# A change to a kernel

A Trainium2 kernel in raw Bass. Each change is traced through the code before it is run; then its result is given, and at the end why.

## The inputs

From the reference program:

~~~python
kernel_name = 'mk_adaln_attn_ffn_d1_seqx_r8_685fd6'
~~~

The reference program's inputs, by name, type and shape:

~~~text
x: float32 [128, 32, 256]
cond_2048: float32 [128, 256]
L0_cond_W_ih: float32 [256, 768]
L0_cond_W_hh: float32 [256, 768]
L0_cond_b_ih: float32 [768]
L0_cond_b_hh: float32 [768]
L0_attn_Wq: float32 [256, 256]
L0_attn_bq: float32 [256]
L0_attn_Wk: float32 [256, 256]
L0_attn_bk: float32 [256]
L0_attn_Wv: float32 [256, 256]
L0_attn_bv: float32 [256]
L0_attn_Wo: float32 [256, 256]
L0_attn_bo: float32 [256]
L0_cond2_coupling: float32 [256, 256]
L0_cond2_bias: float32 [256]
L0_ffn_w_gate: float32 [832, 256]
L0_ffn_w_up: float32 [832, 256]
L0_ffn_w_down: float32 [256, 832]
~~~

## The kernel

This version passes the check below. Parts that the changes do not touch are left out, as marked.

~~~python
from contextlib import ExitStack
import concourse.bass as bass
from concourse import mybir
F32 = mybir.dt.float32
BF16 = mybir.dt.bfloat16
ALU = mybir.AluOpType
ACT = mybir.ActivationFunctionType
X = mybir.AxisListType.X
T = 32
B = 128
NI = 832
NK = 7
DT = 0.01
EPSILON = 0.08
ALPHA = 0.7
BETA = 0.8
CLAMP = 20.0
MAGIC = 12582912.0
TINY = 1e-5
class Engine:
    def __init__(self, name, sem):
        self.name, self.sem, self.count, self.todo, self.seen = name, sem, 0, [], {}
    def __call__(self, make, *waits, inc=True):
        need = []
        for w in waits:
            if w is not None and self.seen.get(id(w[0]), 0) < w[1]:
                self.seen[id(w[0])] = w[1]
# ... lines 28 to 32 left out
    def run(self, eng):
        for make, need, inc in self.todo:
            for sem, value in need:
                eng.wait_ge(sem, value)
            ins = make(eng)
            if inc:
                ins.then_inc(self.sem, 1)
def build(nc, xT, condT, wih, whh, bih, bhh, wq, wk, wv, wo, bqkvo, coupT, cbias, wgT, wuT, wdT, out):
# ... lines 41 to 43 left out
    A = K1 * BETA
    SH = ALPHA / BETA
    with ExitStack() as ctx:
        def sb(name, shape, dt=F32):
            return ctx.enter_context(nc.sbuf_tensor(name, shape, dt))
        def sem(name):
            return ctx.enter_context(nc.semaphore(name))
        PS = ctx.enter_context(nc.psum_tensor("PS", [128, 8, 512], F32))
        x_s = sb("x_s", [128, 2, T * B])
        h_s = sb("h_s", [128, 2, T * B])
        q_s = sb("q_s", [128, 2, T * B])
        k_s = sb("k_s", [128, 2, T * B])
        x1n = k_s[:, :, :].rearrange("p c n -> p (c n)").rearrange("p (t d) -> p t d", d=256)
        cond = sb("cond", [128, 2, B])
        wrk = sb("wrk", [128, 4864])
        coup = sb("coup", [128, 2, 256])
        wo_s = sb("wo_s", [128, 2, 256])
        wqkv = sb("wqkv", [128, 3, 2, 256])
        bi = sb("bi", [128, 6])
        bh = sb("bh", [128, 6])
        bg = sb("bg", [128, 6])
        ba = sb("ba", [128, 4, 2])
        cb = sb("cb", [128, 2])
        ident = sb("ident", [128, 128])
        identb = sb("identb", [128, 128], BF16)
        ones = sb("ones", [128, 128])
        wg_q = sb("wg_q", [128, 2, NI], BF16)
        wu_q = sb("wu_q", [128, 2, NI], BF16)
        wd_q = sb("wd_q", [128, NK, 256], BF16)
        wsum = sb("wsum", [128, 4])
        wmean = sb("wmean", [128, 4])
        wscale = sb("wscale", [128, 4])
        big = sb("big", [128, 9216])
        s_pe, s_act, s_dve, s_pool = sem("s_pe"), sem("s_act"), sem("s_dve"), sem("s_pool")
        PE, AC, DV, PO = (Engine("tensor", s_pe), Engine("scalar", s_act),
                          Engine("vector", s_dve), Engine("gpsimd", s_pool))
        SP = Engine("sync", None)
        dma_sems = []
        def load(dst, src, *waits):
            s = sem(f"ld{len(dma_sems)}")
            dma_sems.append(s)
            SP(lambda e: e.dma_start(dst, src).then_inc(s, 16), *waits, inc=False)
            return (s, 16)
        kp = lambda d: d.rearrange("(k p) n -> p k n", p=128)
        xv = xT.rearrange("(k p) t b -> p k t b", p=128)
        whh_s = wrk[:, 0:1536].rearrange("p (k n) -> p k n", k=2)
        wih_s = wrk[:, 1536:3072].rearrange("p (k n) -> p k n", k=2)
        l_wih = load(wih_s, kp(wih))
        l_x = []
        def load_x(n):
            dst = x_s[:, :, n * 512:(n + 1) * 512].rearrange("p k (t b) -> p k t b", b=B)
            l_x.append([load(dst[:, k], xv[:, k, 4 * n:4 * n + 4, :]) for k in range(2)])
        load_x(0)
        l_bi, l_bh = load(bi[:, :], bih), load(bh[:, :], bhh)
        l_whh = load(whh_s, kp(whh))
        l_cond = load(cond[:, :, :], kp(condT))
        l_ba = load(ba[:, :, :], bqkvo)
        l_wqkv = [load(wqkv[:, i], kp(w)) for i, w in enumerate((wq, wk, wv))]
        load_x(1)
        wstage = wrk[:, 3072:3072 + 2 * NI]
        l_wg = load(wstage.rearrange("p (k n) -> p k n", k=2), kp(wgT))
        for n in range(2, 8):
            load_x(n)
        l_wo = load(wo_s[:, :, :], kp(wo))
        l_coup = load(coup[:, :, :], kp(coupT))
        l_cb = load(cb[:, :], cbias)
        t_o = PO(lambda e: e.memset(ones[:, :], 1.0))
        t_i = PO(lambda e: e.memset(ident[:, :], 0.0))
        t_id = PO(lambda e: e.affine_select(out=ident[:, :], in_=ident[:, :], compare_op=ALU.not_equal, fill=1.0,
                                            base=0, pattern=[[-1, 128]], channel_multiplier=1), t_i)
        t_idb = PO(lambda e: e.tensor_copy(identb[:, :], ident[:, :]), t_id)
        t_bg = DV(lambda e: e.tensor_tensor(bg[:, 0:4], bi[:, 0:4], bh[:, 0:4], ALU.add), l_bi, l_bh)
        t_bg = DV(lambda e: e.tensor_copy(bg[:, 4:6], bi[:, 4:6]), l_bi)
        def quantise(i, src, dst, loaded, size):
            t = DV(lambda e: e.tensor_reduce(wsum[:, i:i + 1], src, X, ALU.add, apply_absolute_value=True), loaded)
            t = PE(lambda e: e.matmul(PS[:, 7, i:i + 1], ones[:, :], wsum[:, i:i + 1], start=True, stop=True), t, t_o)
            t = DV(lambda e: e.tensor_scalar(wmean[:, i:i + 1], PS[:, 7, i:i + 1], 1.0 / size, TINY,
                                             ALU.mult, ALU.max), t)
            t = DV(lambda e: e.reciprocal(wscale[:, i:i + 1], wmean[:, i:i + 1]), t)
            t2 = DV(lambda e: e.tensor_scalar(dst, src, wscale[:, i:i + 1], 0.5, ALU.mult, ALU.is_gt), t)
            t1 = DV(lambda e: e.tensor_scalar(src, src, wscale[:, i:i + 1], -0.5, ALU.mult, ALU.is_lt), t2)
            return DV(lambda e: e.tensor_tensor(dst, dst, src, ALU.subtract), t1)
        gi = big[:, 0:6144].rearrange("p (r m n) -> p r m n", r=2, m=6)
        g_ar, g_r, g_u, g_v, g_n, g_az, g_z, g_o, g_zh, g_a, g_h0, g_h1 = (
            big[:, 6144 + 256 * i:6144 + 256 * (i + 1)] for i in range(12))
        bulk_free = [None] * 4
        bulk_n = [0]
        def bulk(weight, moving, evacuate, *waits):
            slot = bulk_n[0] % 4
            bulk_n[0] += 1
            bank = 3 + slot
            for k in range(2):
                t = PE(lambda e, k=k: e.matmul(PS[:, bank, :], weight(k), moving(k), start=k == 0, stop=k == 1),
                       bulk_free[slot], *waits, inc=k == 1)
            def later():
                bulk_free[slot] = evacuate(PS[:, bank, :], t)
                return bulk_free[slot]
            return later
        t_gi = {}
        gi_read = [None, None]
        def gi_unit(n, m):
            later = bulk(lambda k: wih_s[:, k, m * 128:(m + 1) * 128], lambda k: x_s[:, k, n * 512:(n + 1) * 512],
                           lambda p, t: AC(lambda e: e.activation(gi[:, n % 2, m, :], p, ACT.Identity,
                                                                  bias=bg[:, m:m + 1]), t, t_bg, gi_read[n % 2]),
                           l_wih, *l_x[n])
            def evac():
                t_gi[n] = later()
            return evac
        t_h = {}
        def qk_unit(n, i):
            w, m = divmod(i, 2)
            dst = (q_s, k_s)[w][:, m, :].rearrange("p (b t) -> p b t", t=T)[:, :, 4 * n:4 * n + 4]
            return bulk(lambda k: wqkv[:, w, k, m * 128:(m + 1) * 128], lambda k: hb[:, k, :, 4 * n:4 * n + 4],
                        lambda p, t: AC(lambda e: e.activation(dst, p.rearrange("p (b t) -> p b t", t=4),
                                                               ACT.Identity, bias=ba[:, w, m:m + 1]), t, l_ba),
                        l_wqkv[w], t_h[4 * n + 3])
        for m in range(6):
            gi_unit(0, m)()
        hprev = lambda k: cond[:, k, :]
        hfull = cond[:, :, :]
        tk_prev = t_wz = None
        hb = h_s[:, :, :].rearrange("p k (b t) -> p k b t", t=T)
        t_hp = l_cond
        t_ar = t_az = t_u = None
        PR, PN, PZ = PS[:, 0, 0:256], PS[:, 1, 0:256], PS[:, 2, 0:256]
        two = lambda a: a.rearrange("p (m n) -> p m n", m=2)
        t_oz = None
        fill = []
        t_qk = None
        for t in range(T):
            n, col = t // 4, (t % 4) * B
            gis = gi[:, n % 2, :, col:col + B]
            tk = {}
            for name, bank, m0, free in (("r", 0, 0, t_ar), ("n", 1, 4, t_u), ("z", 2, 2, t_az)):
                for m in range(2):
                    for k in range(2):
                        tk[name] = PE(lambda e, bank=bank, m=m, m0=m0, k=k, hp=hprev: e.matmul(
                            PS[:, bank, m * 128:(m + 1) * 128], whh_s[:, k, (m0 + m) * 128:(m0 + m + 1) * 128],
                            hp(k), start=k == 0, stop=k == 1), free, t_hp, l_whh, inc=(m, k) == (1, 1))
            if t % 4 == 0:
                fill = [(gi_unit, n + 1, m) for m in range(6)] if n < 7 else []
                if n > 0:
                    fill = [f for i in range(4) for f in fill[i * 3 // 2:(i + 1) * 3 // 2] + [(qk_unit, n - 1, i)]]
            share = -(-len(fill) // (4 - t % 4))
            evacs = [f(*a) for f, *a in fill[:share]]
            fill = fill[share:]
            t_ar = DV(lambda e, g=gis: e.tensor_tensor(two(g_ar), two(PR), g[:, 0:2], ALU.add), tk["r"], t_gi[n])
            t_r = AC(lambda e: e.activation(g_r, g_ar, ACT.Sigmoid), t_ar)
# ... lines 192 to 195 left out
            t_v = DV(lambda e, g=gis: e.tensor_tensor(two(g_v), two(g_u), g[:, 4:6], ALU.add), t_u)
            t_n = AC(lambda e: e.activation(g_n, g_v, ACT.Tanh), t_v)
# ... lines 198 to 202 left out
            t_a = DV(lambda e: e.tensor_tensor(g_a, g_n, g_o, ALU.mult), t_n, t_oz)
            hnew = two((g_h0, g_h1)[t % 2])
            t_hp = DV(lambda e, hn=hnew: e.tensor_tensor(hn, two(g_a), two(g_zh), ALU.add), t_a, t_zh,
# ... lines 206 to 208 left out
            hprev = lambda k, hn=hnew: hn[:, k]
# ... lines 210 to 212 left out
            if t == 4:
                t_wg = quantise(0, wstage, wg_q[:, :, :].rearrange("p k n -> p (k n)"),
                                l_wg, NI * 256)
                l_wu = load(wstage.rearrange("p (k n) -> p k n", k=2), kp(wuT), t_wg)
            if t == 8:
                t_wu = quantise(1, wstage, wu_q[:, :, :].rearrange("p k n -> p (k n)"),
                                l_wu, NI * 256)
            if t == 8:
                wdst = wrk[:, 3072:3072 + 1792]
                t_wz = DV(lambda e: e.memset(wrk[64:128, 3072 + 1536:3072 + 1792], 0.0), t_wu)
                wdv = wdst.rearrange("p (k n) -> p k n", k=NK)
                l_wd = [load(wdv[:, 0:6], wdT[0:768, :].rearrange("(k p) n -> p k n", p=128), t_wu),
                        load(wdv[0:64, 6], wdT[768:832, :], t_wu)]
            if t == 13:
                DV(lambda e: e.tensor_scalar(wsum[:, 3:4], wsum[:, 0:1], 1.0, None, ALU.mult), t_wz, l_wd[0], l_wd[1])
                t_wd = quantise(2, wdst, wd_q[:, :, :].rearrange("p k n -> p (k n)"), l_wd[0], NI * 256)
        for i in range(4):
            t_qk = qk_unit(7, i)()
        Vs = [big[:, 1024 * r:1024 * (r + 1)].rearrange("p (g n) -> p g n", g=4) for r in range(2)]
        PT = [big[:, 2048 + 2048 * r:4096 + 2048 * r].rearrange("p (u n) -> p u n", u=16) for r in range(2)]
# ... lines 233 to 235 left out
        t_old = [t_hp, gi_read[0], gi_read[1], t_oz, t_h[T - 1]]
# ... lines 237 to 241 left out
        a_S, a_V, a_Vp, a_sc, a_sm, a_e, a_p, a_PT, a_pv, a_F, a_o = ({} for _ in range(11))
        def unit(g, hd):
            return (hd % 2) * 8 + g * 2 + hd // 2
        def a_scores(i):
            for g in range(4):
                for hd in range(4):
                    a, kk, cc, u = 64 * (hd % 2), hd // 2, (4 * i + g) * 128, unit(g, hd)
                    a_S[i] = PE(lambda e, a=a, kk=kk, cc=cc, u=u: e.matmul(
                        PS[:, u // 4, u % 4 * 128:(u % 4 + 1) * 128], q_s[a:a + 64, kk, cc:cc + 128],
                        k_s[a:a + 64, kk, cc:cc + 128], start=True, stop=True),
                        t_qk, t_az, bulk_free[0], a_sc.get(i - 1), inc=hd == 3 and g == 3)
        def a_values(i, hf):
            for g in (2 * hf, 2 * hf + 1):
                for k in range(2):
                    r = PE(lambda e, k=k, g=g: e.matmul(
                        PS[:, 4, (g % 2) * 256:(g % 2) * 256 + 256], h_s[:, k, (4 * i + g) * 128:(4 * i + g + 1) * 128],
                        wqkv[:, 2, k, :], start=k == 0, stop=k == 1), a_V.get("free"), t_h[T - 1], bulk_free[1],
                        l_wqkv[2], inc=k == 1)
            a_Vp[i, hf] = r
        def a_keep_values(i, hf):
            a_V["free"] = a_V[i] = AC(lambda e: e.activation(
                Vs[i % 2][:, 2 * hf:2 * hf + 2, :].rearrange("p g n -> p (g n)"), PS[:, 4, :], ACT.Copy),
                a_Vp[i, hf], a_pv.get(i - 2), *t_old)
        def a_keep_scores(i):
            for r in quads:
                a_sc[i] = AC(lambda e, r=r: e.activation(Sc[r], banks[r, :, r], ACT.Copy, scale=0.5),
                             a_S[i], a_sm.get(i - 1), *t_old)
        def a_maximum(i):
            r = DV(lambda e: e.tensor_reduce(mx, Sc, X, ALU.max), a_sc[i], *t_old)
            a_sm[i] = DV(lambda e: e.tensor_tensor(Sm, Sc, bc(mx), ALU.subtract), r, a_e.get(i - 1))
        def a_exp(i):
            a_e[i] = AC(lambda e: e.activation(Ee, Sm, ACT.Exp), a_sm[i], a_p.get(i - 1))
        def a_normal(i):
            r = DV(lambda e: e.tensor_reduce(sm, Ee, X, ALU.add), a_e[i])
            r = DV(lambda e: e.reciprocal(ri, sm), r)
            a_p[i] = DV(lambda e: e.tensor_tensor(Pn, Ee, bc(ri), ALU.mult), r)
        def a_turn(i):
            for r in quads:
                a_PT[i] = DV(lambda e, r=r: e.transpose(PT[i % 2][r, :, r], Pn[r, :, :]), a_p[i], t_zero[i % 2],
                             a_pv.get(i - 2))
        def a_feats(i):
            for g in range(4):
                for hd in range(4):
                    a, off = 64 * (hd % 2), ((g % 2) * 2 + hd // 2) * 128
                    a_pv[i] = PE(lambda e, a=a, g=g, hd=hd, off=off: e.matmul(
                        PS[a:a + 64, 5 + g // 2, off:off + 128], Vs[i % 2][:, g, hd * 64:(hd + 1) * 64],
                        PT[i % 2][:, unit(g, hd), :], start=True, stop=True),
                        a_PT[i], a_V[i], a_F.get(i - 1), bulk_free[2], bulk_free[3], inc=hd == 3 and g == 3)
        def a_keep_feats(i):
            for kk in range(2):
                a_F[i] = AC(lambda e, kk=kk: e.activation(
                    q_s[:, kk, i * 512:(i + 1) * 512].rearrange("p (g n) -> p g n", g=4), feats[:, :, kk, :],
                    ACT.Identity, bias=ba[:, 2, kk:kk + 1]), a_pv[i], a_S[i])
        def a_project(i, m):
            for k in range(2):
                r = PE(lambda e, k=k: e.matmul(
                    PS[:, 7, :], wo_s[:, k, m * 128:(m + 1) * 128], q_s[:, k, i * 512:(i + 1) * 512],
                    start=k == 0, stop=k == 1), a_F[i], a_o.get("free"), l_wo, t_wd, inc=k == 1)
            a_o[i, m] = r
        def a_add(i, m):
            xd = x_s[:, m, :].rearrange("p (t b) -> p t b", b=B)[:, :, 16 * i:16 * i + 16]
            a_o["free"] = DV(lambda e: e.scalar_tensor_tensor(
                xd, PS[:, 7, :].rearrange("p (b t) -> p t b", t=T), ba[:, 3, m:m + 1], xd,
                ALU.add, ALU.add), a_o[i, m])
        for i in range(10):
# ... lines 307 to 312 left out
            if now:
# ... lines 314 to 318 left out
                a_keep_values(i, 1)
# ... lines 320 to 331 left out
        t_x1 = a_o["free"]
        t_cb = DV(lambda e: e.tensor_scalar(cb[:, :], cb[:, :], SH, None, ALU.subtract), l_cb)
        x1_bank, x1_done, t_dd = {}, {}, {}
        def x1_turn(n):
            bank = 2 + n % 4
            for j in range(4):
                r = PE(lambda e, j=j: e.transpose(
                    PS[:, bank, j * 128:(j + 1) * 128], x_s[:, j % 2, (2 * n + j // 2) * B:(2 * n + j // 2 + 1) * B],
                    ident[:, :]), t_x1, x1_bank.get(n % 4), t_id, a_sc[7], a_V[7], a_F[7], inc=j == 3)
            x1_done[n] = r
        def x1_keep(n):
            bank = 2 + n % 4
            dst = x1n[:, 2 * n:2 * n + 2, :].rearrange("p t d -> p (t d)")
            x1_bank[n % 4] = AC(lambda e: e.activation(dst, PS[:, bank, :], ACT.Copy), x1_done[n], a_S[7])
        def drive(n):
            for k in range(2):
                t_dd[n] = AC(lambda e, k=k: e.activation(
                    x_s[:, k, n * 512:(n + 1) * 512], x_s[:, k, n * 512:(n + 1) * 512], ACT.Identity,
                    bias=cb[:, k:k + 1]), t_cb, x1_done[2 * n + 1])
# ... lines 351 to 353 left out
        for n in (0, 1):
            x1_keep(n)
        def PQ(make, *waits):
            return PO(make, *waits, (s_pool, PO.count))
        pos = [0]
        h_all = h_s[:, :, :].rearrange("p k n -> p (k n)")
        def take(n):
            if pos[0] < 8192 < pos[0] + n:
                pos[0] = 8192
            a, at = (h_all, pos[0]) if pos[0] < 8192 else (big, pos[0] - 8192)
            pos[0] += n
            return a[:, at:at + n]
# ... lines 366 to 371 left out
        G = [take(256) for _ in range(2)]
# ... lines 373 to 388 left out
        assert pos[0] <= 8192 + 9216
# ... lines 390 to 393 left out
        t_old = (s_act, AC.count)
        t_mag = DV(lambda e: e.memset(mag, MAGIC), t_old, (s_pe, PE.count))
        for dst, f in ((cA, c), (cB, 2 * c), (cC, c / 3)):
            t_cp = DV(lambda e, dst=dst, f=f: e.tensor_scalar(dst, coup[:, :, :], f, None, ALU.mult), l_coup, t_mag)
# ... lines 398 to 404 left out
        L = {}
        F = [{} for _ in range(T)]
        def scales(src, base, w0, n, ready, keep):
            col = lambda i, n=1: sm_[:, base + i:base + i + n]
            t = {}
            def biggest():
                t[0] = DV(lambda e: e.tensor_reduce(col(0), src, X, ALU.max, apply_absolute_value=True), ready())
            def inverse():
                t[1] = DV(lambda e: e.tensor_scalar(col(0), col(0), TINY, 1.0 / 127.0, ALU.max, ALU.mult), t[0])
            def scale():
                t[2] = DV(lambda e: e.reciprocal(col(1), col(0)), t[1])
            def factors():
                t[3] = DV(lambda e: e.tensor_scalar(col(2, n), wmean[:, w0:w0 + n], col(0), None, ALU.mult), t[1])
                keep(t[0], t[2], t[3])
# ... lines 419 to 423 left out
        def f_turn_q(t):
            for k in range(2):
                r = PE(lambda e, k=k: e.transpose(pq[:, k * 128:(k + 1) * 128], qn[t % 3][:, k * 128:(k + 1) * 128],
                                                  ident[:, :]), F[t]["q"], L.get("qf"), L.get("qiT"), inc=k == 1)
            L["b6"] = L["qn", t % 3] = r
        def f_scale_q(t):
            def keep(read, s1, d1):
                F[t]["s1"], F[t]["d1"] = s1, d1
            b6 = L["b6"]
            parts = scales(pq, 4 * (t % 4), 0, 2, lambda: b6, keep)
            def biggest():
                parts[0]()
                L["sc"] = (s_dve, DV.count)
            return [biggest] + parts[1:]
        def f_mult_q(t):
            L["qf"] = F[t]["qf"] = AC(lambda e: e.activation(
                qf, pq, ACT.Identity, scale=sm_[:, 4 * (t % 4) + 1:4 * (t % 4) + 2], bias=mag[:, 0:1]),
                F[t]["s1"], t_mag, L.get("qi"), L["b6"])
        def f_round_q(t):
            L["qi"] = F[t]["qi"] = DV(lambda e: e.tensor_scalar(qi, qf, MAGIC, None, ALU.subtract), F[t]["qf"],
                                      L.get("qiTp"))
        def f_turn_qi(t):
            for k in range(2):
                r = PE(lambda e, k=k: e.transpose(pqi[:, k * 128:(k + 1) * 128], qi[:, k * 128:(k + 1) * 128],
                                                  identb[:, :]), F[t]["qi"], L["qf"], L["sc"], t_idb, inc=k == 1)
            L["b6"] = L["qiTp"] = r
        def f_keep_qi(t):
            L["qiT"] = F[t]["qiT"] = AC(lambda e: e.activation(
                qiT[t % 2], pqi.rearrange("p (k n) -> p k n", k=2), ACT.Copy), L["b6"], L.get("sc"),
                L.get(("up", t % 2)))
        def f_gate(t):
            for s in range(2):
                for k in range(2):
                    r = PE(lambda e, s=s, k=k: e.matmul(pg[:, s], qiT[t % 2][:, k, :],
                                                        wg_q[:, k, s * 416:(s + 1) * 416],
                                                        start=k == 0, stop=k == 1),
                           F[t]["qiT"], L.get("sg"), x1_bank[0], x1_bank[1], inc=(s, k) == (1, 1))
            F[t]["g"] = r
        def f_silu(t):
            L["sg"] = F[t]["sg"] = AC(lambda e: e.activation(
                half(sg), pg, ACT.Silu, scale=sm_[:, 4 * (t % 4) + 2:4 * (t % 4) + 3]), F[t]["g"], F[t]["d1"],
                L.get("hN"))
        def f_up(t):
            for s in range(2):
                for k in range(2):
                    r = PE(lambda e, s=s, k=k: e.matmul(pu[:, s], qiT[t % 2][:, k, :],
                                                        wu_q[:, k, s * 416:(s + 1) * 416],
                                                        start=k == 0, stop=k == 1),
                           F[t]["qiT"], L.get("hN"), x1_bank[2], x1_bank[3], inc=(s, k) == (1, 1))
            F[t]["u"] = L["up", t % 2] = r
        def f_mult_h(t):
            L["hN"] = F[t]["hN"] = DV(lambda e: e.scalar_tensor_tensor(
                half(hN), pu, sm_[:, 4 * (t % 4) + 3:4 * (t % 4) + 4], half(sg), ALU.mult, ALU.mult),
                F[t]["u"], F[t]["sg"], L.get("hf"))
        def f_scale_h(t):
            def keep(read, s2, d2):
                F[t]["s2"], F[t]["d2"] = s2, d2
            return scales(hN, 16 + 4 * (t % 4), 2, 1, lambda: F[t]["hN"], keep)
        def f_mult_hs(t):
            L["hf"] = F[t]["hf"] = AC(lambda e: e.activation(
                hf, hN, ACT.Identity, scale=sm_[:, 17 + 4 * (t % 4):18 + 4 * (t % 4)], bias=mag[:, 0:1]),
                F[t]["s2"], L.get("hq"))
        def f_round_h(t):
            L["hq"] = F[t]["hq"] = AC(lambda e: e.activation(hq, hf, ACT.Copy, bias=-MAGIC), F[t]["hf"],
                                      L.get("hqTp"))
        def f_turn_h(t):
            for k in range(NK):
                n = min(128, NI - k * 128)
                r = PE(lambda e, k=k, n=n: e.transpose(ph[0:n, k * 128:(k + 1) * 128], hq[:, k * 128:k * 128 + n],
                                                       identb[:, :]), F[t]["hq"], L.get("o"), inc=k == NK - 1)
            F[t]["hqTp"] = L["hqTp"] = r
        def f_keep_h(t):
            AC(lambda e: e.activation(hqT[:, 0:6, :], ph[:, 0:768].rearrange("p (k n) -> p k n", k=6), ACT.Copy),
               F[t]["hqTp"], L.get("down"))
            F[t]["hqT"] = AC(lambda e: e.activation(hqT[0:64, 6, :], ph[0:64, 768:896], ACT.Copy))
        def f_down(t):
            for k in range(NK):
                n = min(128, NI - k * 128)
                r = PE(lambda e, k=k, n=n: e.matmul(po, hqT[0:n, k, :], wd_q[0:n, k, :],
                                                    start=k == 0, stop=k == NK - 1), F[t]["hqT"], inc=k == NK - 1)
            F[t]["down"] = L["down"] = r
        def f_out(t):
            o = ob[t % 2]
            L["o"] = DV(lambda e: e.scalar_tensor_tensor(o, po, sm_[:, 18 + 4 * (t % 4):19 + 4 * (t % 4)],
                                                         x1n[:, t, :], ALU.mult, ALU.add),
                        F[t]["down"], F[t]["d2"], L.get(("out", t % 2)))
            SP(lambda e: e.dma_start(out[:, t, :], o).then_inc(s_out[t % 2], 16), L["o"], inc=False)
            L["out", t % 2] = (s_out[t % 2], 16 * (t // 2 + 1))
        s_out = [sem("s_out0"), sem("s_out1")]
        PLAN = {"v": {1: f_scale_q, 4: f_round_q, 10: f_mult_h, 11: f_scale_h, 17: f_out},
                "a": {2: f_mult_q, 6: f_keep_qi, 8: f_silu, 12: f_mult_hs, 13: f_round_h, 15: f_keep_h},
                "p": {0: f_turn_q, 5: f_turn_qi, 7: f_gate, 9: f_up, 14: f_turn_h, 16: f_down}}
        def fillers(engine, slot, among=()):
            mine = []
            for k in sorted(PLAN[engine], reverse=True):
# ... lines 519 to 530 left out
        R = {}
        for t in range(T):
# ... lines 533 to 535 left out
            for s in range(4):
# ... lines 537 to 545 left out
                V = {}
                def stt(name, out, x, f, y, *waits, op=ALU.mult, then=ALU.add):
                    def go():
                        V[name] = DV(lambda e: e.scalar_tensor_tensor(out, x, f, y, op, then),
                                     *[w() if callable(w) else w for w in waits])
                    return go
                sub = 3.0 if s < 3 else 3.0 + 3.0 / c
# ... lines 553 to 562 left out
                    def clip_p(px=px):
                        V["p"] = DV(lambda e: e.tensor_scalar(px, pz, CLAMP - SH, -CLAMP - SH, ALU.min, ALU.max),
                                    R["qp", (t - 1) % 3], V["pz"])
# ... lines 566 to 577 left out
                else:
                    bases = [("Z", Z, t_Z), ("q3", qs[1], t_q3)]
                def add(m, i, n, w, x, *waits):
                    return PE(lambda e: e.matmul(PS[:, m, 0:128], w, x[:, 0:128], start=i == 0, stop=i == n - 1),
                              *waits, ps_read[m] if i == 0 else None, inc=i == n - 1)
                cm = lambda a, m: a[:, m * 128:(m + 1) * 128]
                n = 2 + len(bases)
# ... lines 585 to 618 left out
                if s == 1:
                    t_q3 = nt[1]
                def linear(dst, x, f, y, *waits):
                    r = PQ(lambda e: e.tensor_scalar(s3, x, f, 0.0, ALU.mult, ALU.add), *waits)
                    return r, PQ(lambda e: e.tensor_tensor(dst, s3, y, ALU.add))
                if s == 0:
# ... lines 625 to 652 left out
        for slot in range(4 * T, 4 * T + 18):
            for engine in "vap":
                fillers(engine, slot)
        SP(lambda e: e.wait_ge(s_out[0], 16 * 16), inc=False)
        SP(lambda e: e.wait_ge(s_out[1], 16 * 16), inc=False)
        block = ctx.enter_context(nc.Block())
        for E in (PE, AC, DV, PO, SP):
            def body(eng, E=E):
                E.run(eng)
            {"tensor": block.tensor, "scalar": block.scalar, "vector": block.vector, "gpsimd": block.gpsimd,
             "sync": block.sync}[E.name](body)
def kernel(x, cond_2048, L0_cond_W_ih, L0_cond_W_hh, L0_cond_b_ih, L0_cond_b_hh, L0_attn_Wq, L0_attn_bq,
# ... lines 665 to 670 left out
    def cols(b):
        return np.asarray(b).reshape(-1, 128).T
# ... lines 673 to 685 left out
    args = [nc.dram_tensor(k, v.shape, mb.dt.from_np(v.dtype), kind="ExternalInput").ap() for k, v in arrays.items()]
    out = nc.dram_tensor("out", (128, 32, 256), mb.dt.float32, kind="ExternalOutput").ap()
# ... lines 688 to 691 left out
~~~

## The check

Each version is built for the chip and then run in the instruction-level simulator with its race detector on. The run must end, and the outputs must be finite and agree with the reference within bounds. A version can fail by a data race, a semaphore race, a deadlock, NaN or inf, wrong values, a read of memory that it has not written, or a refusal by the build. The simulator fills memory that was never written with NaN and refuses most reads of bytes that still belong to an earlier tile. The race detector takes semaphore waits and drains, with what follows from them, as order. Queue order serves between TensorE's matmuls and transposes, except in the row-tile case below; on another engine it does not order a compute instruction's write after an earlier compute instruction's read, whatever the distance. It also counts as data races, when nothing orders them, two engines on one PSUM bank and 32-partition quadrant, reads included; two matmuls from different row tiles of one tiling mode into one bank and quadrant; and two Pool instructions in which different Q7 cores both read or both write the same 16 partitions, the cores being counted from each operand's start partition. A wait on an engine's compute instruction covers its earlier compute instructions. Most reads of SBUF or PSUM bytes last written under another tensor's name are refused, padding included.

## Change 1, to the kernel above

~~~diff
--- before.py
+++ after.py
@@ -3,6 +3,7 @@
 from concourse import mybir
 F32 = mybir.dt.float32
 BF16 = mybir.dt.bfloat16
+F32R = mybir.dt.float32r
 ALU = mybir.AluOpType
 ACT = mybir.ActivationFunctionType
 X = mybir.AxisListType.X
@@ -55,10 +56,9 @@
         k_s = sb("k_s", [128, 2, T * B])
         x1n = k_s[:, :, :].rearrange("p c n -> p (c n)").rearrange("p (t d) -> p t d", d=256)
         cond = sb("cond", [128, 2, B])
-        wrk = sb("wrk", [128, 4864])
-        coup = sb("coup", [128, 2, 256])
-        wo_s = sb("wo_s", [128, 2, 256])
-        wqkv = sb("wqkv", [128, 3, 2, 256])
+        wrk = sb("wrk", [128, 1536])
+        wv_s = sb("wv_s", [128, 2, 256])
+        part = sb("part", [128, 9216])
         bi = sb("bi", [128, 6])
         bh = sb("bh", [128, 6])
         bg = sb("bg", [128, 6])
@@ -67,13 +67,10 @@
         ident = sb("ident", [128, 128])
         identb = sb("identb", [128, 128], BF16)
         ones = sb("ones", [128, 128])
-        wg_q = sb("wg_q", [128, 2, NI], BF16)
-        wu_q = sb("wu_q", [128, 2, NI], BF16)
-        wd_q = sb("wd_q", [128, NK, 256], BF16)
         wsum = sb("wsum", [128, 4])
         wmean = sb("wmean", [128, 4])
         wscale = sb("wscale", [128, 4])
-        big = sb("big", [128, 9216])
+        big = sb("big", [128, 8256])
         s_pe, s_act, s_dve, s_pool = sem("s_pe"), sem("s_act"), sem("s_dve"), sem("s_pool")
         PE, AC, DV, PO = (Engine("tensor", s_pe), Engine("scalar", s_act),
                           Engine("vector", s_dve), Engine("gpsimd", s_pool))
@@ -86,27 +83,33 @@
             return (s, 16)
         kp = lambda d: d.rearrange("(k p) n -> p k n", p=128)
         xv = xT.rearrange("(k p) t b -> p k t b", p=128)
-        whh_s = wrk[:, 0:1536].rearrange("p (k n) -> p k n", k=2)
-        wih_s = wrk[:, 1536:3072].rearrange("p (k n) -> p k n", k=2)
+        halves = lambda a: a.rearrange("p (k n) -> p k n", k=2)
+        whh_s = halves(wrk[:, :])
+        wih_s = halves(k_s[:, 0, 0:1536])
+        wqk_s = k_s[:, 1, 0:1024].rearrange("p (w k n) -> p w k n", w=2, k=2)
         l_wih = load(wih_s, kp(wih))
         l_x = []
-        def load_x(n):
+        def load_x(n, *waits):
             dst = x_s[:, :, n * 512:(n + 1) * 512].rearrange("p k (t b) -> p k t b", b=B)
-            l_x.append([load(dst[:, k], xv[:, k, 4 * n:4 * n + 4, :]) for k in range(2)])
-        load_x(0)
+            return [load(dst[:, k], xv[:, k, 4 * n:4 * n + 4, :], *waits) for k in range(2)]
+        l_x.append(load_x(0))
         l_bi, l_bh = load(bi[:, :], bih), load(bh[:, :], bhh)
         l_whh = load(whh_s, kp(whh))
         l_cond = load(cond[:, :, :], kp(condT))
         l_ba = load(ba[:, :, :], bqkvo)
-        l_wqkv = [load(wqkv[:, i], kp(w)) for i, w in enumerate((wq, wk, wv))]
-        load_x(1)
-        wstage = wrk[:, 3072:3072 + 2 * NI]
-        l_wg = load(wstage.rearrange("p (k n) -> p k n", k=2), kp(wgT))
+        l_wqk = [load(wqk_s[:, i], kp(w)) for i, w in enumerate((wq, wk))]
+        l_wv = load(wv_s[:, :, :], kp(wv))
+        l_x.append(load_x(1))
         for n in range(2, 8):
-            load_x(n)
-        l_wo = load(wo_s[:, :, :], kp(wo))
-        l_coup = load(coup[:, :, :], kp(coupT))
+            l_x.append(load_x(n))
         l_cb = load(cb[:, :], cbias)
+        raw = lambda a: a.bitcast(F32R)
+        wo_s = halves(wrk[:, 832:1344])
+        coup = halves(h_s[:, 0, 832:1344])
+        wg_q = halves(wrk[:, 0:832].bitcast(BF16))
+        wu_q = halves(h_s[:, 0, 0:832].bitcast(BF16))
+        wd_q = h_s[:, 0, 1344:2240].bitcast(BF16).rearrange("p (k n) -> p k n", k=NK)
+        stages = [k_s[:, 0, 0:1792], k_s[:, 1, 0:1792], h_s[:, 1, 0:1792]]
         t_o = PO(lambda e: e.memset(ones[:, :], 1.0))
         t_i = PO(lambda e: e.memset(ident[:, :], 0.0))
         t_id = PO(lambda e: e.affine_select(out=ident[:, :], in_=ident[:, :], compare_op=ALU.not_equal, fill=1.0,
@@ -114,51 +117,95 @@
         t_idb = PO(lambda e: e.tensor_copy(identb[:, :], ident[:, :]), t_id)
         t_bg = DV(lambda e: e.tensor_tensor(bg[:, 0:4], bi[:, 0:4], bh[:, 0:4], ALU.add), l_bi, l_bh)
         t_bg = DV(lambda e: e.tensor_copy(bg[:, 4:6], bi[:, 4:6]), l_bi)
-        def quantise(i, src, dst, loaded, size):
-            t = DV(lambda e: e.tensor_reduce(wsum[:, i:i + 1], src, X, ALU.add, apply_absolute_value=True), loaded)
-            t = PE(lambda e: e.matmul(PS[:, 7, i:i + 1], ones[:, :], wsum[:, i:i + 1], start=True, stop=True), t, t_o)
-            t = DV(lambda e: e.tensor_scalar(wmean[:, i:i + 1], PS[:, 7, i:i + 1], 1.0 / size, TINY,
-                                             ALU.mult, ALU.max), t)
-            t = DV(lambda e: e.reciprocal(wscale[:, i:i + 1], wmean[:, i:i + 1]), t)
-            t2 = DV(lambda e: e.tensor_scalar(dst, src, wscale[:, i:i + 1], 0.5, ALU.mult, ALU.is_gt), t)
-            t1 = DV(lambda e: e.tensor_scalar(src, src, wscale[:, i:i + 1], -0.5, ALU.mult, ALU.is_lt), t2)
-            return DV(lambda e: e.tensor_tensor(dst, dst, src, ALU.subtract), t1)
-        gi = big[:, 0:6144].rearrange("p (r m n) -> p r m n", r=2, m=6)
-        g_ar, g_r, g_u, g_v, g_n, g_az, g_z, g_o, g_zh, g_a, g_h0, g_h1 = (
-            big[:, 6144 + 256 * i:6144 + 256 * (i + 1)] for i in range(12))
+        a_o = {}
+        def quantise(i, src, dst, free, *loaded):
+            t = {}
+            def mean():
+                r = DV(lambda e: e.tensor_reduce(wsum[:, i:i + 1], src, X, ALU.add, apply_absolute_value=True),
+                       *loaded)
+                t[0] = PE(lambda e: e.matmul(PS[:, 7, i:i + 1], ones[:, :], wsum[:, i:i + 1], start=True, stop=True),
+                          r, t_o, a_o.get("free"))
+                a_o["free"] = t[0]
+            def scale():
+                a_o["free"] = r = DV(lambda e: e.tensor_scalar(wmean[:, i:i + 1], PS[:, 7, i:i + 1],
+                                                               1.0 / (NI * 256), TINY, ALU.mult, ALU.max), t[0])
+                r = DV(lambda e: e.reciprocal(wscale[:, i:i + 1], wmean[:, i:i + 1]), r)
+                t[1] = DV(lambda e: e.tensor_scalar(dst, src, wscale[:, i:i + 1], 0.5, ALU.mult, ALU.is_gt), r, free())
+            def lower():
+                t[2] = DV(lambda e: e.tensor_scalar(src, src, wscale[:, i:i + 1], -0.5, ALU.mult, ALU.is_lt), t[1])
+            def difference():
+                t_wq[i] = DV(lambda e: e.tensor_tensor(dst, dst, src, ALU.subtract), t[2])
+            return [mean, scale, lower, difference]
+        t_wq = {}
+        gi = big[:, 0:3072].rearrange("p (r m n) -> p r m n", r=2, m=6)
+        g_r, g_u, g_az, g_z, g_o, g_zh, g_h0, g_h1 = (
+            big[:, 3072 + 256 * i:3328 + 256 * i] for i in range(8))
+        wih_hi, wih_lo = (halves(part[:, 1536 * i:1536 * (i + 1)]) for i in range(2))
+        wqk_hi, wqk_lo = (part[:, 3072 + 1024 * i:4096 + 1024 * i].rearrange("p (w k n) -> p w k n", w=2, k=2)
+                          for i in range(2))
+        x_hi, x_lo = ([halves(part[:, at + 512 * r:at + 512 * (r + 1)]) for r in range(2)] for at in (5120, 6144))
+        h_hi, h_lo = ([halves(part[:, at + 512 * r:at + 512 * (r + 1)]) for r in range(2)] for at in (7168, 8192))
         bulk_free = [None] * 4
         bulk_n = [0]
-        def bulk(weight, moving, evacuate, *waits):
+        def bulk(passes, n, evacuate, *waits):
             slot = bulk_n[0] % 4
             bulk_n[0] += 1
-            bank = 3 + slot
-            for k in range(2):
-                t = PE(lambda e, k=k: e.matmul(PS[:, bank, :], weight(k), moving(k), start=k == 0, stop=k == 1),
-                       bulk_free[slot], *waits, inc=k == 1)
+            p = PS[:, 3 + slot, 0:n]
+            for i, (weight, moving) in enumerate(passes):
+                t = PE(lambda e, i=i, w=weight, x=moving: e.matmul(p, w, x, start=i == 0, stop=i == len(passes) - 1),
+                       bulk_free[slot], *waits, inc=i == len(passes) - 1)
             def later():
-                bulk_free[slot] = evacuate(PS[:, bank, :], t)
+                bulk_free[slot] = evacuate(p, t)
                 return bulk_free[slot]
-            return later
-        t_gi = {}
+            return later, t
+        t_gi, t_xs, x_read = {}, {}, {}
         gi_read = [None, None]
+        def split_x(n, c0, size, hi_engine, lo_engine):
+            xs = x_s[:, :, n * 256 + c0:n * 256 + c0 + size]
+            hi, lo = (a[n % 2][:, :, c0:c0 + size] for a in (x_hi, x_lo))
+            if hi_engine is AC:
+                r = AC(lambda e: e.activation(raw(hi), xs, ACT.Copy), *l_x[n // 2], x_read.get(n - 2))
+            else:
+                r = hi_engine(lambda e: e.tensor_copy(raw(hi), xs), *l_x[n // 2], x_read.get(n - 2))
+            t_xs[n] = lo_engine(lambda e: e.tensor_tensor(raw(lo), xs, hi, ALU.subtract), r)
         def gi_unit(n, m):
-            later = bulk(lambda k: wih_s[:, k, m * 128:(m + 1) * 128], lambda k: x_s[:, k, n * 512:(n + 1) * 512],
-                           lambda p, t: AC(lambda e: e.activation(gi[:, n % 2, m, :], p, ACT.Identity,
-                                                                  bias=bg[:, m:m + 1]), t, t_bg, gi_read[n % 2]),
-                           l_wih, *l_x[n])
+            ms, ns = slice(m * 128, (m + 1) * 128), slice(n * 256, (n + 1) * 256)
+            if n == 0:
+                passes = [(wih_s[:, k, ms], x_s[:, k, ns]) for k in range(2)]
+                waits = [l_wih, *l_x[0]]
+            else:
+                passes = [(raw(w[:, k, ms]), raw(x[:, k, :])) for k in range(2)
+                          for w, x in ((wih_lo, x_hi[n % 2]), (wih_hi, x_lo[n % 2]), (wih_hi, x_hi[n % 2]))]
+                waits = [t_wih, t_xs[n]]
+            later, x_read[n] = bulk(passes, 256,
+                                    lambda p, t: AC(lambda e: e.activation(gi[:, n % 2, m, :], p, ACT.Identity,
+                                                                           bias=bg[:, m:m + 1]),
+                                                    t, t_bg, gi_read[n % 2]), *waits)
             def evac():
                 t_gi[n] = later()
             return evac
         t_h = {}
-        def qk_unit(n, i):
+        h_read = {}
+        def qk_unit(j, i):
             w, m = divmod(i, 2)
-            dst = (q_s, k_s)[w][:, m, :].rearrange("p (b t) -> p b t", t=T)[:, :, 4 * n:4 * n + 4]
-            return bulk(lambda k: wqkv[:, w, k, m * 128:(m + 1) * 128], lambda k: hb[:, k, :, 4 * n:4 * n + 4],
-                        lambda p, t: AC(lambda e: e.activation(dst, p.rearrange("p (b t) -> p b t", t=4),
-                                                               ACT.Identity, bias=ba[:, w, m:m + 1]), t, l_ba),
-                        l_wqkv[w], t_h[4 * n + 3])
+            ms = slice(m * 128, (m + 1) * 128)
+            dst = (q_s, k_s)[w][:, m, :].rearrange("p (b t) -> p t b", t=T)[:, 2 * j:2 * j + 2, :]
+            lo, hi = h_lo[j % 2], h_hi[j % 2]
+            passes = [(raw(a[:, k, ms]), raw(x[:, k, :])) for k in range(2)
+                      for a, x in ((wqk_lo[:, w], hi), (wqk_hi[:, w], lo), (wqk_hi[:, w], hi))]
+            later, h_read[j] = bulk(passes, 256,
+                                    lambda p, t: AC(lambda e: e.activation(dst, p.rearrange("p (t b) -> p t b", t=2),
+                                                                           ACT.Identity, bias=ba[:, w, m:m + 1]),
+                                                    t, l_ba), t_wqk, t_hs[2 * j + 1])
+            return later
+        t_wh = DV(lambda e: e.tensor_copy(raw(wih_hi), wih_s), l_wih)
         for m in range(6):
             gi_unit(0, m)()
+        split_x(1, 0, 256, DV, DV)
+        t_wih = DV(lambda e: e.tensor_tensor(raw(wih_lo), wih_s, wih_hi, ALU.subtract), t_wh)
+        r = DV(lambda e: e.tensor_copy(raw(wqk_hi), wqk_s), *l_wqk)
+        t_wqk = DV(lambda e: e.tensor_tensor(raw(wqk_lo), wqk_s, wqk_hi, ALU.subtract), r)
+        t_hs = {}
         hprev = lambda k: cond[:, k, :]
         hfull = cond[:, :, :]
         tk_prev = t_wz = None
@@ -168,10 +215,9 @@
         PR, PN, PZ = PS[:, 0, 0:256], PS[:, 1, 0:256], PS[:, 2, 0:256]
         two = lambda a: a.rearrange("p (m n) -> p m n", m=2)
         t_oz = None
-        fill = []
         t_qk = None
         for t in range(T):
-            n, col = t // 4, (t % 4) * B
+            n, col = t // 2, t % 2 * B
             gis = gi[:, n % 2, :, col:col + B]
             tk = {}
             for name, bank, m0, free in (("r", 0, 0, t_ar), ("n", 1, 4, t_u), ("z", 2, 2, t_az)):
@@ -180,66 +226,57 @@
                         tk[name] = PE(lambda e, bank=bank, m=m, m0=m0, k=k, hp=hprev: e.matmul(
                             PS[:, bank, m * 128:(m + 1) * 128], whh_s[:, k, (m0 + m) * 128:(m0 + m + 1) * 128],
                             hp(k), start=k == 0, stop=k == 1), free, t_hp, l_whh, inc=(m, k) == (1, 1))
-            if t % 4 == 0:
-                fill = [(gi_unit, n + 1, m) for m in range(6)] if n < 7 else []
+            if t % 2 == 0:
+                left = [(gi_unit, n + 1, m) for m in range(6)] if n < 15 else []
                 if n > 0:
-                    fill = [f for i in range(4) for f in fill[i * 3 // 2:(i + 1) * 3 // 2] + [(qk_unit, n - 1, i)]]
-            share = -(-len(fill) // (4 - t % 4))
-            evacs = [f(*a) for f, *a in fill[:share]]
-            fill = fill[share:]
-            t_ar = DV(lambda e, g=gis: e.tensor_tensor(two(g_ar), two(PR), g[:, 0:2], ALU.add), tk["r"], t_gi[n])
-            t_r = AC(lambda e: e.activation(g_r, g_ar, ACT.Sigmoid), t_ar)
+                    left = [f for i in range(4) for f in left[i * 3 // 2:(i + 1) * 3 // 2] + [(qk_unit, n - 1, i)]]
+                fill, left = left[:(len(left) + 1) // 2], left[(len(left) + 1) // 2:]
+            else:
+                fill = left
+            evacs = [f(*a) for f, *a in fill]
+            t_ar = DV(lambda e, g=gis: e.tensor_tensor(two(g_r), two(PR), g[:, 0:2], ALU.add), tk["r"], t_gi[n])
+            t_r = AC(lambda e: e.activation(g_r, g_r, ACT.Sigmoid), t_ar)
             for m in range(2):
                 t_u = DV(lambda e, m=m: e.scalar_tensor_tensor(
                     g_u[:, m * 128:(m + 1) * 128], PN[:, m * 128:(m + 1) * 128], bh[:, 4 + m:5 + m],
                     g_r[:, m * 128:(m + 1) * 128], ALU.add, ALU.mult), t_r, tk["n"])
-            t_v = DV(lambda e, g=gis: e.tensor_tensor(two(g_v), two(g_u), g[:, 4:6], ALU.add), t_u)
-            t_n = AC(lambda e: e.activation(g_n, g_v, ACT.Tanh), t_v)
+            t_v = DV(lambda e, g=gis: e.tensor_tensor(two(g_u), two(g_u), g[:, 4:6], ALU.add), t_u)
+            t_n = AC(lambda e: e.activation(g_u, g_u, ACT.Tanh), t_v)
             t_az = DV(lambda e, g=gis: e.tensor_tensor(two(g_az), two(PZ), g[:, 2:4], ALU.add), tk["z"], t_oz)
             gi_read[n % 2] = t_az
             t_z = AC(lambda e: e.activation(g_z, g_az, ACT.Sigmoid), t_az)
             t_oz = AC(lambda e: e.activation(g_o, g_az, ACT.Sigmoid, scale=-1.0), t_az)
             t_zh = PO(lambda e, hf=hfull: e.tensor_tensor(two(g_zh), two(g_z), hf, ALU.mult), t_z, t_hp)
-            t_a = DV(lambda e: e.tensor_tensor(g_a, g_n, g_o, ALU.mult), t_n, t_oz)
+            t_a = DV(lambda e: e.tensor_tensor(g_u, g_u, g_o, ALU.mult), t_n, t_oz)
             hnew = two((g_h0, g_h1)[t % 2])
-            t_hp = DV(lambda e, hn=hnew: e.tensor_tensor(hn, two(g_a), two(g_zh), ALU.add), t_a, t_zh,
+            t_hp = DV(lambda e, hn=hnew: e.tensor_tensor(hn, two(g_u), two(g_zh), ALU.add), t_a, t_zh,
                       t_h.get(t - 2), tk_prev)
             tk_prev = tk["z"]
             t_h[t] = PO(lambda e, hn=hnew, t=t: e.tensor_copy(hb[:, :, :, t], hn), t_hp)
+            hi, lo = (a[t // 2 % 2][:, :, t % 2 * B:(t % 2 + 1) * B] for a in (h_hi, h_lo))
+            r = AC(lambda e, hn=hnew, hi=hi: e.activation(raw(hi), hn, ACT.Copy), t_hp, h_read.get(t // 2 - 2))
+            t_hs[t] = PO(lambda e, hn=hnew, hi=hi, lo=lo: e.tensor_tensor(raw(lo), hn, hi, ALU.subtract), r)
             hprev = lambda k, hn=hnew: hn[:, k]
             hfull = hnew
             for f in evacs:
                 t_qk = f() or t_qk
-            if t == 4:
-                t_wg = quantise(0, wstage, wg_q[:, :, :].rearrange("p k n -> p (k n)"),
-                                l_wg, NI * 256)
-                l_wu = load(wstage.rearrange("p (k n) -> p k n", k=2), kp(wuT), t_wg)
-            if t == 8:
-                t_wu = quantise(1, wstage, wu_q[:, :, :].rearrange("p k n -> p (k n)"),
-                                l_wu, NI * 256)
-            if t == 8:
-                wdst = wrk[:, 3072:3072 + 1792]
-                t_wz = DV(lambda e: e.memset(wrk[64:128, 3072 + 1536:3072 + 1792], 0.0), t_wu)
-                wdv = wdst.rearrange("p (k n) -> p k n", k=NK)
-                l_wd = [load(wdv[:, 0:6], wdT[0:768, :].rearrange("(k p) n -> p k n", p=128), t_wu),
-                        load(wdv[0:64, 6], wdT[768:832, :], t_wu)]
-            if t == 13:
-                DV(lambda e: e.tensor_scalar(wsum[:, 3:4], wsum[:, 0:1], 1.0, None, ALU.mult), t_wz, l_wd[0], l_wd[1])
-                t_wd = quantise(2, wdst, wd_q[:, :, :].rearrange("p k n -> p (k n)"), l_wd[0], NI * 256)
+            if n < 14:
+                split_x(n + 2, t % 2 * B, B, AC, PO)
         for i in range(4):
-            t_qk = qk_unit(7, i)()
+            t_qk = qk_unit(15, i)()
+        l_wo = load(wo_s, kp(wo), tk["z"])
         Vs = [big[:, 1024 * r:1024 * (r + 1)].rearrange("p (g n) -> p g n", g=4) for r in range(2)]
         PT = [big[:, 2048 + 2048 * r:4096 + 2048 * r].rearrange("p (u n) -> p u n", u=16) for r in range(2)]
         Sc, Sm, Ee, Pn = (big[:, 6144 + 512 * i:6656 + 512 * i].rearrange("p (u n) -> p u n", u=16)
                           for i in range(4))
         mx, sm, ri = (big[:, 8192 + 16 * i:8208 + 16 * i] for i in range(3))
-        t_old = [t_hp, gi_read[0], gi_read[1], t_oz, t_h[T - 1]]
+        t_old = [t_hp, gi_read[0], gi_read[1], t_oz, t_h[T - 1], t_hs[T - 1], h_read[15]]
         t_zero = [PO(lambda e, r=r: e.memset(PT[r][:, :, :], 0.0), *t_old) for r in range(2)]
         banks = PS[:, 0:4, :].rearrange("p g n -> p (g n)").rearrange("p (u n) -> p u n", u=16)
         feats = PS[:, 5:7, :].rearrange("p g n -> p (g n)").rearrange("p (g k n) -> p g k n", g=4, k=2)
         bc = lambda v: v.rearrange("p (u o) -> p u o", o=1).broadcast_to([128, 16, 32])
         quads = [slice(32 * j, 32 * j + 32) for j in range(4)]
-        a_S, a_V, a_Vp, a_sc, a_sm, a_e, a_p, a_PT, a_pv, a_F, a_o = ({} for _ in range(11))
+        a_S, a_V, a_Vp, a_sc, a_sm, a_e, a_p, a_PT, a_pv, a_F = ({} for _ in range(10))
         def unit(g, hd):
             return (hd % 2) * 8 + g * 2 + hd // 2
         def a_scores(i):
@@ -255,8 +292,8 @@
                 for k in range(2):
                     r = PE(lambda e, k=k, g=g: e.matmul(
                         PS[:, 4, (g % 2) * 256:(g % 2) * 256 + 256], h_s[:, k, (4 * i + g) * 128:(4 * i + g + 1) * 128],
-                        wqkv[:, 2, k, :], start=k == 0, stop=k == 1), a_V.get("free"), t_h[T - 1], bulk_free[1],
-                        l_wqkv[2], inc=k == 1)
+                        wv_s[:, k, :], start=k == 0, stop=k == 1), a_V.get("free"), t_h[T - 1], bulk_free[1],
+                        l_wv, inc=k == 1)
             a_Vp[i, hf] = r
         def a_keep_values(i, hf):
             a_V["free"] = a_V[i] = AC(lambda e: e.activation(
@@ -296,13 +333,18 @@
             for k in range(2):
                 r = PE(lambda e, k=k: e.matmul(
                     PS[:, 7, :], wo_s[:, k, m * 128:(m + 1) * 128], q_s[:, k, i * 512:(i + 1) * 512],
-                    start=k == 0, stop=k == 1), a_F[i], a_o.get("free"), l_wo, t_wd, inc=k == 1)
+                    start=k == 0, stop=k == 1), a_F[i], a_o.get("free"), l_wo, inc=k == 1)
             a_o[i, m] = r
+        a_add_last = [None]
         def a_add(i, m):
             xd = x_s[:, m, :].rearrange("p (t b) -> p t b", b=B)[:, :, 16 * i:16 * i + 16]
-            a_o["free"] = DV(lambda e: e.scalar_tensor_tensor(
+            a_add_last[0] = a_o["free"] = DV(lambda e: e.scalar_tensor_tensor(
                 xd, PS[:, 7, :].rearrange("p (b t) -> p t b", t=T), ba[:, 3, m:m + 1], xd,
                 ALU.add, ALU.add), a_o[i, m])
+        steps = []
+        def step():
+            if steps:
+                steps.pop(0)()
         for i in range(10):
             now, one, two_ = i < 8, 0 <= i - 1 < 8, 0 <= i - 2 < 8
             if now:
@@ -316,6 +358,7 @@
                 a_values(i, 1)
                 a_maximum(i)
                 a_exp(i)
+                step()
                 a_keep_values(i, 1)
             if two_:
                 a_add(i - 2, 0)
@@ -329,7 +372,22 @@
             if one:
                 a_feats(i - 1)
                 a_keep_feats(i - 1)
-        t_x1 = a_o["free"]
+            step()
+            if i == 3:
+                l_coup = load(coup, kp(coupT), a_Vp[3, 1])
+                part_of = lambda a: halves(a[:, 0:2 * NI])
+                l_w = [load(part_of(stages[0]), kp(wgT), a_S[3]), load(part_of(stages[1]), kp(wuT), a_S[3])]
+                wdv = stages[2].rearrange("p (k n) -> p k n", k=NK)
+                l_wd = [load(wdv[:, 0:6], wdT[0:768, :].rearrange("(k p) n -> p k n", p=128), a_Vp[3, 1]),
+                        load(wdv[0:64, 6], wdT[768:832, :], a_Vp[3, 1])]
+                t_wz = DV(lambda e: e.memset(stages[2][64:128, 1536:1792], 0.0), a_Vp[3, 1])
+                flat = lambda a: a.rearrange("p k n -> p (k n)")
+                steps = (quantise(0, stages[0][:, 0:2 * NI], flat(wg_q), lambda: tk["z"], l_w[0]) +
+                         quantise(1, stages[1][:, 0:2 * NI], flat(wu_q), lambda: a_Vp[3, 1], l_w[1]) +
+                         quantise(2, stages[2], flat(wd_q), lambda: a_Vp[4, 1], t_wz, *l_wd))
+        t_x1 = a_add_last[0]
+        while steps:
+            step()
         t_cb = DV(lambda e: e.tensor_scalar(cb[:, :], cb[:, :], SH, None, ALU.subtract), l_cb)
         x1_bank, x1_done, t_dd = {}, {}, {}
         def x1_turn(n):
@@ -342,7 +400,7 @@
         def x1_keep(n):
             bank = 2 + n % 4
             dst = x1n[:, 2 * n:2 * n + 2, :].rearrange("p t d -> p (t d)")
-            x1_bank[n % 4] = AC(lambda e: e.activation(dst, PS[:, bank, :], ACT.Copy), x1_done[n], a_S[7])
+            x1_bank[n % 4] = AC(lambda e: e.activation(dst, PS[:, bank, :], ACT.Copy), x1_done[n], a_S[7], t_wq[0], t_wq[1])
         def drive(n):
             for k in range(2):
                 t_dd[n] = AC(lambda e, k=k: e.activation(
@@ -356,13 +414,17 @@
         def PQ(make, *waits):
             return PO(make, *waits, (s_pool, PO.count))
         pos = [0]
-        h_all = h_s[:, :, :].rearrange("p k n -> p (k n)")
+        areas = [q_s[:, :, :].rearrange("p k n -> p (k n)"),
+                 h_s[:, :, :].rearrange("p k n -> p (k n)")[:, 2240:8192], big[:, :]]
+        sizes = [8192, 5952, 8256]
         def take(n):
-            if pos[0] < 8192 < pos[0] + n:
-                pos[0] = 8192
-            a, at = (h_all, pos[0]) if pos[0] < 8192 else (big, pos[0] - 8192)
+            if pos[0] + n > sizes[0]:
+                areas.pop(0)
+                sizes.pop(0)
+                pos[0] = 0
+            at = pos[0]
             pos[0] += n
-            return a[:, at:at + n]
+            return areas[0][:, at:at + n]
         qn = [take(256) for _ in range(3)]
         pn = [take(256) for _ in range(2)]
         qs = [take(256) for _ in range(3)]
@@ -386,7 +448,6 @@
         qiT = [take(128).bitcast(BF16).rearrange("p (k n) -> p k n", k=2) for _ in range(2)]
         hq = take(NI // 2).bitcast(BF16)
         hqT = take(NK * 64).bitcast(BF16).rearrange("p (k n) -> p k n", k=NK)
-        assert pos[0] <= 8192 + 9216
         n2 = 1 - A + A * A
         pc = 1 - (A / 3) * (1 + 2 * (1 - A) + 2 * n2 + (1 - 2 * A * n2))
         qc = (K1 / 3) - (A / 3) * (2 * K1 - 2 * A * K1 + 2 * A * A * K1)
@@ -394,7 +455,7 @@
         t_old = (s_act, AC.count)
         t_mag = DV(lambda e: e.memset(mag, MAGIC), t_old, (s_pe, PE.count))
         for dst, f in ((cA, c), (cB, 2 * c), (cC, c / 3)):
-            t_cp = DV(lambda e, dst=dst, f=f: e.tensor_scalar(dst, coup[:, :, :], f, None, ALU.mult), l_coup, t_mag)
+            t_cp = DV(lambda e, dst=dst, f=f: e.tensor_scalar(dst, coup, f, None, ALU.mult), l_coup, t_mag)
         for name, f in (("q2", -2 * c * K1), ("Z", -1 / 3), ("q3", (2 - 2 * c * K1) / 3)):
             t_cp = DV(lambda e, name=name, f=f: e.tensor_scalar(idents[name], ident[:, :], f, None, ALU.mult), t_id)
         condf = cond[:, :, :].rearrange("p k n -> p (k n)")
~~~

### Trace

1. The diff, in order.
- `F32R` is added.
- `wrk` shrinks to 1536 columns; `wv_s` and `part` (9216) are new; `coup`, `wo_s`, `wqkv`, `wg_q`, `wu_q` and `wd_q` stop being tensors; `big` becomes 8256.
- `wih_s` and `wqk_s` move into `k_s`. The stages, quantised weights, `wo_s` and `coup` become views of `k_s`, `h_s` and `wrk`.
- `quantise` becomes four step closures using PS bank 7.
- `gi` becomes 2 x 6 x 256; the gate buffers are partly in place; hi/lo splits live in `part`.
- `bulk` takes a pass list and a width, on banks 3 to 6. `gi_unit` and `qk_unit` work on 256 columns.
- The loop uses groups of 2 steps, with `fill` and `left`. `t_hs` and `split_x` are added per step.
- `l_wo` is loaded after the loop; weights are loaded at i == 3; `step()` calls, `a_add_last`, extra `x1_keep` waits and three `take` areas follow.

2. Does SBUF still fit? Four large tensors: 4 x 32768 = 131072 bytes. `cond` 1024, `wrk` 6144, `wv_s` 2048, `part` 36864 and `big` 33024 bring it to 210176. The small ones: `bi`, `bh`, `bg` 72, `ba` 32, `cb` 8, `ident` 512, `identb` 256, `ones` 512, three `w*` 48, together 1440. The total is 211616. Trainium skill, on its SBUF page, gives about 208 KiB usable. It leaves about 1,200 bytes, enough for small padding. It closes as a fit.

3. Are `wih_s` and `wqk_s` overwritten in `k_s` too early? The first write of `k_s` as keys is the evacuation of `qk_unit(0, 2)`. It waits on its matmul, which waits on `t_wqk`. That DVE instruction comes after `t_wh` and `t_wih`, and a wait covers an engine's earlier instructions. The `gi_unit(0, m)` matmuls that read `wih_s` are earlier on PE and covered by the same PE wait. Closed.

4. Are the split operands written before use? `x_hi[1]`/`x_lo[1]` come from `split_x(1, 0, 256, DV, DV)`, waited on through `t_xs[1]`. `split_x(2, ...)` runs in halves at t=0 and t=1 into slot 0, before the `gi_unit(2, m)` units of t=2 read `t_xs[2]`. At t=2, `split_x(3)` waits on `x_read[1]`, the last `gi_unit(1, 5)` matmul. For h, t=4 writes slot 0 after `h_read.get(0)`, set by the `qk_unit(0, 3)` issued at t=3. Closed.

5. Do the in-place gate buffers race? `t_ar` of step t+1 writes `g_r`, read by `t_u` of step t. It waits on `tk["r"]`, whose matmuls waited on `t_hp`, a later DVE instruction than `t_u`. `g_u` is rewritten after `t_r`, which follows `t_ar`. `g_az` waits on `t_oz`. The new readers of `hnew` are the ACT copy and the Pool subtract `t_hs[t]`. At t+2 `t_hp` waits on `t_zh`, a later Pool instruction than `t_hs[t]`, and that one waited for the ACT copy. All closed.

6. How many bulk units are open at once? The slot rule is `slot = bulk_n[0] % 4`, and the matmuls take `bulk_free[slot]` as it stands when `bulk` is called. `bulk_free[slot]` changes only inside `later()`, and the loop calls the `evacs` after the step's last `t_hs`. So at most four units may be open in one step.
- Before the loop, six `gi_unit(0, m)()` each evacuate at once: `bulk_n` = 6.
- t=0: n=0, `left` has 6, `fill` has 3: slots 2, 3, 0. t=1: 3 more: slots 1, 2, 3. `bulk_n` = 12.
- t=2: n=1, `left` has 6 gi units and 4 qk units, 10 in all. `(10 + 1) // 2` = 5, so `fill` has 5: gi(2,0), qk(0,0), gi(2,1), gi(2,2), qk(0,1). The slots are 0, 1, 2, 3, 0.
The old code shared ten units over four steps, 3, 3, 2, 2, so four slots were enough.

7. Does another wait hold the fifth unit back until the first is evacuated? At t=2 the first unit, `gi_unit(2, 0)`, writes `PS[:, 3, 0:256]`. The fifth, `qk_unit(0, 1)`, writes the same `PS[:, 3, 0:256]` with `start` on its first pass. Its waits are `bulk_free[0]`, `t_wqk` and `t_hs[1]`. `bulk_free[0]` is the evacuation of the last slot-0 unit of t=0, and `t_hs[1]` is a Pool instruction of t=1. None is the ACT evacuation of `gi_unit(2, 0)`, which is queued on ACT after the sigmoids, the tanh and the h copy of t=2. That evacuation waits on the first unit's PE count, on `t_bg` and on `gi_read[0]`, so it does not order the later PE write after its read either.

8. What follows? The PE write and the ACT read of bank 3, all four quadrants, are unordered. The Trainium skill's PSUM page says two engines on one bank and quadrant at once collide, and that the chip does not arbitrate. Even without a cycle of overlap, the evacuation of `gi(2,0)` may read sums of `qk(0,1)`, giving wrong gates. The same holds at t=3 (units 17 to 21, slots 1, 2, 3, 0, 1: bank 4 twice), at a middle step such as t=16, and up to t=29. At t=30 and t=31 n is 15, so only four qk units exist, two per step. After the loop `qk_unit(15, i)()` evacuates at once.

9. Could it hang instead? The fifth unit waits only for things already queued, and ACT waits on PE counts that PE reaches. No cycle appears.

10. The remaining places. `wo_s` in `wrk` loads after `tk["z"]`, the last `whh_s` read. `wg_q` occupies `wrk[:, 0:832]`, clear of `wo_s` at 832:1344. The stages in `k_s` columns 0:1792 wait on `a_S[3]`, which has read columns up to 2047, and scores 4 to 7 read from 2048. The `h_s` stage and `coup` wait on `a_Vp[3, 1]` likewise. `wd_q` ends at 2240, past 2048, and waits on `a_Vp[4, 1]`, which has read up to 2559. Bank 7 in `quantise` is chained through `a_o["free"]`. These close. Whether the builder accepts a float32r output on Pool is something the Trainium skill does not say.

11. Weighing: the five-units-on-four-slots fault is in printed lines, arises at the third step and has no ordering wait on any schedule. Wrong values would be its consequence, but the race detector meets the unordered PSUM access first. A refusal over float32r is only a remote alternative. The forecast is a data race on PSUM bank 3 at t=2.

Verdict before the run: it fails with a data race (chance of passing: 4 in 100).

### Result

The version failed with a data race.

~~~text
PsumBankConflict: PSUM bank conflict (core 0): Activation READ(PS) and the earlier PE WRITE(PS) both use PSUM bank 3, partitions 0-31, and nothing orders them: the earlier instruction is PE instruction #114 and engine Activation is only synchronized with PE instructions through #90.
Prior Instruction I-188 :  PE Matmult out=[dt.float32@PS_set+1536:[[4096, 128], [1, 256]]] in=[dt.float32r@part_set+7424:[[9216, 128], [1, 256]], dt.float32r@part_set+3456:[[9216, 128], [1, 128]]] start_tensor_calc=False stop_tensor_calc=True tile_size=(128, 128) tile_position=(0, 0)  update:S[s_pe]++1
Current Instruction I-4496 : ACT Activation wait:S[s_pe]>=22 out=[dt.float32@big_set:[[8256, 128], [1, 256]]] in=[dt.float32@PS_set+1536:[[4096, 128], [1, 256]], dt.float32@bg_set:[[6, 128], [1, 1]], 1, 0] func=ActivationFunctionType.Identity  update:S[s_act]++1
~~~

## Trying a fix

Steps 6 to 8: ACT I-4496 reads bank 3 against PE #114, known only through #90. Five slots fit; bank 7 is idle until attention. Separately, `a_project(7, ...)` overwrites bank 7 between `mean` and `scale` of `quantise(2, ...)`; pair them, only at the iteration's end.

~~~diff
--- before.py
+++ after.py
@@ -136,5 +136,5 @@
             def difference():
                 t_wq[i] = DV(lambda e: e.tensor_tensor(dst, dst, src, ALU.subtract), t[2])
-            return [mean, scale, lower, difference]
+            return [lambda: (mean(), scale()), lower, difference]
         t_wq = {}
         gi = big[:, 0:3072].rearrange("p (r m n) -> p r m n", r=2, m=6)
@@ -146,8 +146,8 @@
         x_hi, x_lo = ([halves(part[:, at + 512 * r:at + 512 * (r + 1)]) for r in range(2)] for at in (5120, 6144))
         h_hi, h_lo = ([halves(part[:, at + 512 * r:at + 512 * (r + 1)]) for r in range(2)] for at in (7168, 8192))
-        bulk_free = [None] * 4
+        bulk_free = [None] * 5
         bulk_n = [0]
         def bulk(passes, n, evacuate, *waits):
-            slot = bulk_n[0] % 4
+            slot = bulk_n[0] % 5
             bulk_n[0] += 1
             p = PS[:, 3 + slot, 0:n]
@@ -359,5 +359,4 @@
                 a_maximum(i)
                 a_exp(i)
-                step()
                 a_keep_values(i, 1)
             if two_:
~~~

No step opens more than five units, so each reused bank waits for its evacuation. The first attention write to bank 7 waits on `a_F[0]`, a later ACT instruction than every evacuation. The paired mean and scale run when no projection awaits its add. Three of the nine quantise steps now fall after the loop, before `x1_keep`. The left-out lines of the last phase, with its moved areas, are the main risk. Chance of passing: 72 in 100.

The patched version passed the check.

The passing run confirms the five-bank rotation: a cure, with `* 5` and `% 5` keeping all five units open in one step. The run was in the simulator, not on a chip. All four edits ran together, so no run shows the bank 7 fault or tests its repair alone; that no projection awaits its add at the iteration's end rests on left-out calls. Given up: one `step()` per iteration, and the interval between `mean` and `scale`. Three steps fall after the loop, against two before.

## Why change 1 failed

The deciding rule is an ordering per bank and quadrant, from the check and the skill's PSUM page. Before the change a step opened at most three units, so four slots were enough.

The second rule is that a free token must cover the last use of the bank: name it, or a later instruction that is ordered after it. `mean` leaves its own PE matmul as the token, which orders no later PE write after the DVE read that `scale` still owes. `a_project` leaves the token unchanged, so a `mean` issued between a projection and its add does not wait for that add either.

A chip would be harmed by the first fault: nothing stops `qk_unit(0, 1)` replacing the gate sums before ACT reads them, and the page says collisions corrupt reads (not run).

The trace in hindsight. Steps 6 and 7 decided it, with the exact pair and bank. Step 10 is false in "Bank 7 in `quantise` is chained through `a_o["free"]`": `mean` leaves the PE token `t[0]` there, not the DVE read in `scale`. At i=4 of the failing version `mean` runs at the first `step()`, before `a_add(2, 0)`, and `scale` at the second. `a_project(2, 0)` must come before that add, and the lines from that `step()` to the add are printed and hold no projection. It therefore comes before `mean`, which overwrites its column 0 with no wait for the add. This second fault was never run alone. The patched version issues `mean` and `scale` together, at an iteration's end or after the loop. The float32r doubt of step 10 is settled for the build: the failing version reached the detector, and the patched version keeps the Pool outputs and passes.

To carry over. When work per step is regrouped over rotating PSUM banks, count the units issued before the first evacuation against the slots. When a free token is shared, check that it covers the last read of the bank, not only the write, and that no read is still owed when another user takes the token.
